# Pacing the embedding gathers on the GpSimd queue with landing waits in the pair-interaction tower

A Trainium2 kernel in raw Bass, reviewed for correctness before it was run.

## The reference

~~~python
import numpy as np
import jax
import jax.numpy as jnp
def _softmax(x, axis=-1):
    return jax.nn.softmax(x, axis=axis)
def _gelu(x):
    return jax.nn.gelu(x, approximate=True)
def _silu(x):
    return jax.nn.silu(x)
def _sigmoid(x):
    return jax.nn.sigmoid(x)
def _layernorm(x, axis=-1, eps=1e-05):
    m = jnp.mean(x, axis=axis, keepdims=True)
    v = jnp.var(x, axis=axis, keepdims=True)
    return (x - m) / jnp.sqrt(v + eps)
def _scatter_add(tgt, idx, src, axis=0):
    return tgt.at[idx].add(src)
def _segment_sum(src, seg, n):
    return jax.ops.segment_sum(src, seg, n)
kernel_name = 'mk_dlrm_tower_d1_rec_r8_158832'
def setup_inputs(seed: int=0):
    np.random.seed(seed)
    _w = jnp.asarray
    def _rec_inputs():
        import jax
        import jax.numpy as jnp
        _tk = jax.random.key(seed)
        dense_ctx = jax.random.normal(jax.random.fold_in(_tk, 190), (2048, 16), jnp.float32)
        ids = jnp.stack([jax.random.randint(jax.random.fold_in(_tk, 200 + f), (2048,), 0, v, jnp.int32) for f, v in enumerate([125000, 1000, 12500, 1000, 125000, 1250, 125000, 1250, 1000, 1000, 1000, 1000, 1000, 1000, 1000, 1250, 1250, 12500, 1000, 1000, 1250, 1000, 1000, 1250, 12500, 12500, 12500, 1250, 1000, 1000, 12500, 1250, 12500, 1250, 1250, 1250, 1250, 1250, 1250, 1250])], axis=1)
        tbl_0 = 0.05 * jax.random.normal(jax.random.fold_in(_tk, 500 + 0), (125000, 64), jnp.float32)
        tbl_1 = 0.05 * jax.random.normal(jax.random.fold_in(_tk, 500 + 1), (1000, 64), jnp.float32)
        tbl_2 = 0.05 * jax.random.normal(jax.random.fold_in(_tk, 500 + 2), (12500, 64), jnp.float32)
        tbl_3 = 0.05 * jax.random.normal(jax.random.fold_in(_tk, 500 + 3), (1000, 64), jnp.float32)
        tbl_4 = 0.05 * jax.random.normal(jax.random.fold_in(_tk, 500 + 4), (125000, 64), jnp.float32)
        tbl_5 = 0.05 * jax.random.normal(jax.random.fold_in(_tk, 500 + 5), (1250, 64), jnp.float32)
        tbl_6 = 0.05 * jax.random.normal(jax.random.fold_in(_tk, 500 + 6), (125000, 64), jnp.float32)
        tbl_7 = 0.05 * jax.random.normal(jax.random.fold_in(_tk, 500 + 7), (1250, 64), jnp.float32)
        tbl_8 = 0.05 * jax.random.normal(jax.random.fold_in(_tk, 500 + 8), (1000, 64), jnp.float32)
        tbl_9 = 0.05 * jax.random.normal(jax.random.fold_in(_tk, 500 + 9), (1000, 64), jnp.float32)
        tbl_10 = 0.05 * jax.random.normal(jax.random.fold_in(_tk, 500 + 10), (1000, 64), jnp.float32)
        tbl_11 = 0.05 * jax.random.normal(jax.random.fold_in(_tk, 500 + 11), (1000, 64), jnp.float32)
        tbl_12 = 0.05 * jax.random.normal(jax.random.fold_in(_tk, 500 + 12), (1000, 64), jnp.float32)
        tbl_13 = 0.05 * jax.random.normal(jax.random.fold_in(_tk, 500 + 13), (1000, 64), jnp.float32)
        tbl_14 = 0.05 * jax.random.normal(jax.random.fold_in(_tk, 500 + 14), (1000, 64), jnp.float32)
        tbl_15 = 0.05 * jax.random.normal(jax.random.fold_in(_tk, 500 + 15), (1250, 64), jnp.float32)
        tbl_16 = 0.05 * jax.random.normal(jax.random.fold_in(_tk, 500 + 16), (1250, 64), jnp.float32)
        tbl_17 = 0.05 * jax.random.normal(jax.random.fold_in(_tk, 500 + 17), (12500, 64), jnp.float32)
        tbl_18 = 0.05 * jax.random.normal(jax.random.fold_in(_tk, 500 + 18), (1000, 64), jnp.float32)
        tbl_19 = 0.05 * jax.random.normal(jax.random.fold_in(_tk, 500 + 19), (1000, 64), jnp.float32)
        tbl_20 = 0.05 * jax.random.normal(jax.random.fold_in(_tk, 500 + 20), (1250, 64), jnp.float32)
        tbl_21 = 0.05 * jax.random.normal(jax.random.fold_in(_tk, 500 + 21), (1000, 64), jnp.float32)
        tbl_22 = 0.05 * jax.random.normal(jax.random.fold_in(_tk, 500 + 22), (1000, 64), jnp.float32)
        tbl_23 = 0.05 * jax.random.normal(jax.random.fold_in(_tk, 500 + 23), (1250, 64), jnp.float32)
        tbl_24 = 0.05 * jax.random.normal(jax.random.fold_in(_tk, 500 + 24), (12500, 64), jnp.float32)
        tbl_25 = 0.05 * jax.random.normal(jax.random.fold_in(_tk, 500 + 25), (12500, 64), jnp.float32)
        tbl_26 = 0.05 * jax.random.normal(jax.random.fold_in(_tk, 500 + 26), (12500, 64), jnp.float32)
        tbl_27 = 0.05 * jax.random.normal(jax.random.fold_in(_tk, 500 + 27), (1250, 64), jnp.float32)
        tbl_28 = 0.05 * jax.random.normal(jax.random.fold_in(_tk, 500 + 28), (1000, 64), jnp.float32)
        tbl_29 = 0.05 * jax.random.normal(jax.random.fold_in(_tk, 500 + 29), (1000, 64), jnp.float32)
        tbl_30 = 0.05 * jax.random.normal(jax.random.fold_in(_tk, 500 + 30), (12500, 64), jnp.float32)
        tbl_31 = 0.05 * jax.random.normal(jax.random.fold_in(_tk, 500 + 31), (1250, 64), jnp.float32)
        tbl_32 = 0.05 * jax.random.normal(jax.random.fold_in(_tk, 500 + 32), (12500, 64), jnp.float32)
        tbl_33 = 0.05 * jax.random.normal(jax.random.fold_in(_tk, 500 + 33), (1250, 64), jnp.float32)
        tbl_34 = 0.05 * jax.random.normal(jax.random.fold_in(_tk, 500 + 34), (1250, 64), jnp.float32)
        tbl_35 = 0.05 * jax.random.normal(jax.random.fold_in(_tk, 500 + 35), (1250, 64), jnp.float32)
        tbl_36 = 0.05 * jax.random.normal(jax.random.fold_in(_tk, 500 + 36), (1250, 64), jnp.float32)
        tbl_37 = 0.05 * jax.random.normal(jax.random.fold_in(_tk, 500 + 37), (1250, 64), jnp.float32)
        tbl_38 = 0.05 * jax.random.normal(jax.random.fold_in(_tk, 500 + 38), (1250, 64), jnp.float32)
        tbl_39 = 0.05 * jax.random.normal(jax.random.fold_in(_tk, 500 + 39), (1250, 64), jnp.float32)
        _rk = jax.random.fold_in(_tk, 7)
        W_top1 = 0.0354441 * jax.random.normal(jax.random.fold_in(_tk, 801), (796, 512), jnp.float32)
        W_top2 = 0.0441942 * jax.random.normal(jax.random.fold_in(_tk, 802), (512, 256), jnp.float32)
        W_top3 = 0.0625 * jax.random.normal(jax.random.fold_in(_tk, 803), (256, 1), jnp.float32)
        b_top1 = jnp.zeros((512,), jnp.float32)
        b_top2 = jnp.zeros((256,), jnp.float32)
        return (dense_ctx, ids, tbl_0, tbl_1, tbl_2, tbl_3, tbl_4, tbl_5, tbl_6, tbl_7, tbl_8, tbl_9, tbl_10, tbl_11, tbl_12, tbl_13, tbl_14, tbl_15, tbl_16, tbl_17, tbl_18, tbl_19, tbl_20, tbl_21, tbl_22, tbl_23, tbl_24, tbl_25, tbl_26, tbl_27, tbl_28, tbl_29, tbl_30, tbl_31, tbl_32, tbl_33, tbl_34, tbl_35, tbl_36, tbl_37, tbl_38, tbl_39, W_top1, b_top1, W_top2, b_top2, W_top3)
    dense_ctx, ids, tbl_0, tbl_1, tbl_2, tbl_3, tbl_4, tbl_5, tbl_6, tbl_7, tbl_8, tbl_9, tbl_10, tbl_11, tbl_12, tbl_13, tbl_14, tbl_15, tbl_16, tbl_17, tbl_18, tbl_19, tbl_20, tbl_21, tbl_22, tbl_23, tbl_24, tbl_25, tbl_26, tbl_27, tbl_28, tbl_29, tbl_30, tbl_31, tbl_32, tbl_33, tbl_34, tbl_35, tbl_36, tbl_37, tbl_38, tbl_39, W_top1, b_top1, W_top2, b_top2, W_top3 = _rec_inputs()
    def _L0_rec_setup():
        import jax, jax.numpy as jnp
        import numpy as np
        def _pair_indices(num_fields):
            i_idx, j_idx = np.triu_indices(num_fields, k=1)
            return (jnp.asarray(i_idx), jnp.asarray(j_idx))
        key = jax.random.key(seed)
        k1, k2 = jax.random.split(key)
        B, F, D = (256, 40, 64)
        P = F * (F - 1) // 2
        x = jax.random.normal(k1, (B, F, D), dtype=jnp.float32)
        W = jax.random.normal(k2, (P, D, D), dtype=jnp.float32) * (1.0 / np.sqrt(D))
        return {'x': x, 'W': W}
    _L0_rec_all = _L0_rec_setup()
    _L0_rec_in = {k: v for k, v in _L0_rec_all.items() if k in ('W',)}
    del _L0_rec_all
    return {'dense_ctx': dense_ctx, 'ids': ids, 'tbl_0': tbl_0, 'tbl_1': tbl_1, 'tbl_2': tbl_2, 'tbl_3': tbl_3, 'tbl_4': tbl_4, 'tbl_5': tbl_5, 'tbl_6': tbl_6, 'tbl_7': tbl_7, 'tbl_8': tbl_8, 'tbl_9': tbl_9, 'tbl_10': tbl_10, 'tbl_11': tbl_11, 'tbl_12': tbl_12, 'tbl_13': tbl_13, 'tbl_14': tbl_14, 'tbl_15': tbl_15, 'tbl_16': tbl_16, 'tbl_17': tbl_17, 'tbl_18': tbl_18, 'tbl_19': tbl_19, 'tbl_20': tbl_20, 'tbl_21': tbl_21, 'tbl_22': tbl_22, 'tbl_23': tbl_23, 'tbl_24': tbl_24, 'tbl_25': tbl_25, 'tbl_26': tbl_26, 'tbl_27': tbl_27, 'tbl_28': tbl_28, 'tbl_29': tbl_29, 'tbl_30': tbl_30, 'tbl_31': tbl_31, 'tbl_32': tbl_32, 'tbl_33': tbl_33, 'tbl_34': tbl_34, 'tbl_35': tbl_35, 'tbl_36': tbl_36, 'tbl_37': tbl_37, 'tbl_38': tbl_38, 'tbl_39': tbl_39, 'W_top1': W_top1, 'b_top1': b_top1, 'W_top2': W_top2, 'b_top2': b_top2, 'W_top3': W_top3, 'L0_rec_W': _L0_rec_in['W']}
def reference(dense_ctx, ids, tbl_0, tbl_1, tbl_2, tbl_3, tbl_4, tbl_5, tbl_6, tbl_7, tbl_8, tbl_9, tbl_10, tbl_11, tbl_12, tbl_13, tbl_14, tbl_15, tbl_16, tbl_17, tbl_18, tbl_19, tbl_20, tbl_21, tbl_22, tbl_23, tbl_24, tbl_25, tbl_26, tbl_27, tbl_28, tbl_29, tbl_30, tbl_31, tbl_32, tbl_33, tbl_34, tbl_35, tbl_36, tbl_37, tbl_38, tbl_39, W_top1, b_top1, W_top2, b_top2, W_top3, L0_rec_W):
    import jax
    import jax.numpy as jnp
    def _L0_rec_ref(x, W):
        import jax, jax.numpy as jnp
        import numpy as np
        def _pair_indices(num_fields):
            i_idx, j_idx = np.triu_indices(num_fields, k=1)
            return (jnp.asarray(i_idx), jnp.asarray(j_idx))
        B, F, D = x.shape
        i_idx, j_idx = _pair_indices(F)
        vi = x[:, i_idx, :]
        vj = x[:, j_idx, :]
        viW = jnp.einsum('bpd,pde->bpe', vi, W)
        out = jnp.einsum('bpe,bpe->bp', viW, vj)
        return out
    e = jnp.stack([tbl_0[ids[:, 0]], tbl_1[ids[:, 1]], tbl_2[ids[:, 2]], tbl_3[ids[:, 3]], tbl_4[ids[:, 4]], tbl_5[ids[:, 5]], tbl_6[ids[:, 6]], tbl_7[ids[:, 7]], tbl_8[ids[:, 8]], tbl_9[ids[:, 9]], tbl_10[ids[:, 10]], tbl_11[ids[:, 11]], tbl_12[ids[:, 12]], tbl_13[ids[:, 13]], tbl_14[ids[:, 14]], tbl_15[ids[:, 15]], tbl_16[ids[:, 16]], tbl_17[ids[:, 17]], tbl_18[ids[:, 18]], tbl_19[ids[:, 19]], tbl_20[ids[:, 20]], tbl_21[ids[:, 21]], tbl_22[ids[:, 22]], tbl_23[ids[:, 23]], tbl_24[ids[:, 24]], tbl_25[ids[:, 25]], tbl_26[ids[:, 26]], tbl_27[ids[:, 27]], tbl_28[ids[:, 28]], tbl_29[ids[:, 29]], tbl_30[ids[:, 30]], tbl_31[ids[:, 31]], tbl_32[ids[:, 32]], tbl_33[ids[:, 33]], tbl_34[ids[:, 34]], tbl_35[ids[:, 35]], tbl_36[ids[:, 36]], tbl_37[ids[:, 37]], tbl_38[ids[:, 38]], tbl_39[ids[:, 39]]], axis=1)
    z = _L0_rec_ref(e, L0_rec_W)
    z = z.reshape(z.shape[0], -1)
    h = jnp.concatenate([z, dense_ctx], axis=1)
    h = jnp.maximum(h @ W_top1 + b_top1, 0.0)
    h = jnp.maximum(h @ W_top2 + b_top2, 0.0)
    y = h @ W_top3
    return y
_drawn_inputs = setup_inputs
def setup_inputs(seed=0):
    import zlib
    import numpy as np
    out = dict(_drawn_inputs(seed))
    spreads = {'b_top1': (0.0, 0.1), 'b_top2': (0.0, 0.1)}
    factors = {}
    for name, (base, spread) in spreads.items():
        noise = np.random.default_rng([zlib.crc32(name.encode()), seed]).standard_normal(out[name].shape)
        drawn = base * np.exp(spread * noise) if base else spread * noise
        out[name] = jnp.asarray(drawn.astype(out[name].dtype))
    for name, factor in factors.items():
        out[name] = (out[name] * factor).astype(out[name].dtype)
    return out
~~~

## The kernel before

This version passed the check below.

~~~python
import concourse.bass as bass
from concourse import mybir
from contextlib import ExitStack
BATCH, FIELDS, DIM = 2048, 40, 64
PAIRS = FIELDS * (FIELDS - 1) // 2
DENSE, H1, H2 = 16, 512, 256
P = 128
CB = 512
CHUNKS = BATCH // CB
SUB = CB // P
T = FIELDS // 2
FT = 4
FF = 2 * FT
ROW_TILES = []
SUMB = 4
PRING = 8
LAG = 2
UBUF = 3
GRING = 4
SLOT = 10
WRING = 5
ZSTEPS = 32
ZTWO = 2
TSTEPS = T // 2
M1, M2 = H1 // P, H2 // P
TOP_GROUPS = M1 + M2 + 1
TRANSPOSE_LEAD = 3
GATHER_STEPS = 15
def pair(i, j):
    return i * FIELDS - i * (i + 1) // 2 + (j - i - 1)
def make_steps():
    steps, units, n_units = [], [], 0
    for t in range(T):
        cols = [("col", k, t) for k in range(FT if t in ROW_TILES else 0, t)]
        if t in ROW_TILES:
            apart = len(cols) // SUB
            at = n_units
            n_units += FT
            for s in range(SUB):
                steps.append(("row", t, s))
                units.append(at)
                for x in cols[s * apart:(s + 1) * apart if s + 1 < SUB else None]:
                    steps.append(x)
                    units.append(n_units)
                    n_units += 1
        else:
            for x in cols:
                steps.append(x)
                units.append(n_units)
                n_units += 1
        if t % 2:
            steps.append(("half", t - 1))
            units.append(n_units)
            n_units += 1
    return steps, units, n_units
STEPS, UNITS, N_UNITS = make_steps()
N = len(STEPS)
WSLOTS = N_UNITS // SLOT
assert WSLOTS * SLOT == N_UNITS and WSLOTS % WRING == 0
COLUMNS = [n for n, s in enumerate(STEPS) if s[0] != "row"]
ROWS = [n for n, s in enumerate(STEPS) if s[0] == "row"]
BATCHES = len(COLUMNS) // SUMB
assert BATCHES * SUMB == len(COLUMNS)
GROUPS = -(-len(COLUMNS) // ZSTEPS)
GROUP_BATCHES = ZSTEPS // SUMB
ROW_BLOCK = GROUPS if ROWS else None
ZG = GROUPS + (1 if ROWS else 0)
LAST_BLOCK = GROUPS - 1
DENSE_ROW = 96
LASTK = DENSE_ROW + DENSE
H2_BLOCK = 3
def unit_span(n):
    return UNITS[n], UNITS[n] + (FT if STEPS[n][0] == "row" else 1)
for n in range(N):
    lo, hi = unit_span(n)
    assert lo // (WRING * SLOT) == (hi - 1) // (WRING * SLOT)
SLOT_DONE = [max(n for n in range(N) if unit_span(n)[0] < (x + 1) * SLOT and unit_span(n)[1] > x * SLOT)
             for x in range(WSLOTS)]
def z_place(m, h):
    g = m // ZSTEPS
    s = 2 * (m - g * ZSTEPS) + h
    ways = 3 if g == GROUPS - 1 else 4
    return g, s % ways, s // ways
TILES_OF = [z_place(m, h)[:2] for m in range(len(COLUMNS)) for h in (0, 1)]
TOPS = ([(1, m, q, q == ZG - 1) for m in range(M1) for q in range(ZG)] +
        [(2, m, q, q == M1 - 1) for m in range(M2) for q in range(M1)] +
        [(3, 0, q, q == M2 - 1) for q in range(M2)])
def top_group(item):
    layer, m, _, _ = item
    return {1: 0, 2: M1, 3: M1 + M2}[layer] + m
def make_order():
    out = []
    first_need = {}
    for n, s in enumerate(STEPS):
        for t in ((s[1], s[2]) if s[0] == "col" else (s[1],) if s[0] == "row" else (s[1], s[1] + 1)):
            first_need.setdefault(t // 2, n)
    transposes = []
    for c in range(CHUNKS):
        for i in range(TSTEPS):
            need = c * N + first_need[i] - TRANSPOSE_LEAD
            landed = GATHER_STEPS * (c * TSTEPS + i + 1) + 12
            transposes.append((max(min(need, landed) if c else need, c * N - N + 1, i > 0), c, i))
    sums = [(c, j) for c in range(CHUNKS) for j in range(BATCHES)]
    tops = []
    turns = []
    for c in range(CHUNKS):
        for n in range(N):
            while transposes and transposes[0][0] <= c * N + n:
                out.append(("transpose",) + transposes.pop(0)[1:])
            out.append(("pairs", c, n))
            if n in ROWS:
                out.append(("reduce", c, n))
                if n == ROWS[-1]:
                    turns.append((c * N + n + LAG, c))
            while turns and turns[0][0] <= c * N + n:
                out.append(("turn", turns.pop(0)[1]))
            while sums and sums[0][0] * N + COLUMNS[sums[0][1] * SUMB + SUMB - 1] + LAG <= c * N + n:
                at, j = sums.pop(0)
                out.append(("sum", at, j))
                if j == BATCHES - 1 or (j + 1) % GROUP_BATCHES == 0:
                    out.append(("copy z", at, j // GROUP_BATCHES))
                if j == BATCHES - 1:
                    tops = [("top", at, x) for x in TOPS]
                elif tops:
                    for _ in range(2 if tops[0][2][0] == 1 else 1):
                        if tops:
                            out.append(tops.pop(0))
    for _, c in turns:
        out.append(("turn", c))
    for at, j in sums:
        out.append(("sum", at, j))
        if j == BATCHES - 1 or (j + 1) % GROUP_BATCHES == 0:
            out.append(("copy z", at, j // GROUP_BATCHES))
    out += [("top", CHUNKS - 1, x) for x in TOPS]
    return out
ORDER = make_order()
USES = [o for o in ORDER if o[0] in ("pairs", "transpose", "turn")]
BUFFER = {o: i % UBUF for i, o in enumerate(USES)}
BEFORE = {o: USES[i - UBUF] if i >= UBUF else None for i, o in enumerate(USES)}
Z_COPIES = [(o[1], o[2] if o[0] == "copy z" else ROW_BLOCK) for o in ORDER if o[0] in ("copy z", "turn")]
Z_COPY = {x: i + 1 for i, x in enumerate(Z_COPIES)}
def pair_tower(nc, ids, tables, w_pairs, dense, w1, b1, w2, b2, w3, y):
    f32 = mybir.dt.float32
    i32, u32 = mybir.dt.int32, mybir.dt.uint32
    ALU = mybir.AluOpType
    ACT = mybir.ActivationFunctionType
    ctx = ExitStack()
    with ctx:
        def sb(name, shape, dt=f32):
            return ctx.enter_context(nc.sbuf_tensor(name, shape, dt))
        def sem(name):
            return ctx.enter_context(nc.semaphore(name))
        weights = sb("weights", [P, WRING * SLOT * P])
        index = sb("index", [P, CHUNKS * SUB * FIELDS], i32)
        first_fields = sb("first_fields", [P, 2, SUB, FF * DIM])
        gathered = sb("gathered", [P, GRING, SUB, P])
        emb = sb("emb", [P, 2 * T, CB])
        prod = sb("prod", [P, PRING, 2, CB])
        row_prod = sb("row_prod", [P, 2, FF * DIM])
        row_sums = sb("row_sums", [P, SUB, P])
        z = sb("z", [P, ZG + ZTWO, CB])
        h1 = sb("h1", [P, M1, CB])
        h2 = z[:, H2_BLOCK:H2_BLOCK + M2, :]
        ysb = sb("ysb", [1, CB])
        w12s = sb("w12s", [P, 2, ZG, P])
        w3s = sb("w3s", [P, M2])
        b1s = sb("b1s", [P, M1])
        b2s = sb("b2s", [P, M2])
        ident = sb("ident", [P, P])
        band = sb("band", [P, 62])
        u = ctx.enter_context(nc.psum_tensor("u", [P, UBUF, 2, CB], f32))
        zacc = ctx.enter_context(nc.psum_tensor("zacc", [P, CB], f32))
        tacc = ctx.enter_context(nc.psum_tensor("tacc", [P, CB], f32))
        index_loaded = sem("index_loaded")
        small_loaded = sem("small_loaded")
        w12_loaded = [sem(f"w12_loaded{i}") for i in (0, 1)]
        dense_loaded = sem("dense_loaded")
        ident_made = sem("ident_made")
        band_made = sem("band_made")
        w_loaded = [sem(f"w_loaded{i}") for i in range(WRING)]
        first_gathered = [sem(f"first_gathered{t}") for t in range(FT)]
        rows_gathered = [sem(f"rows_gathered{i}") for i in range(GRING)]
        rows_transposed = sem("rows_transposed")
        emb_ready = sem("emb_ready")
        rows_reduced = sem("rows_reduced")
        rows_turned = sem("rows_turned")
        u_ready = sem("u_ready")
        prod_ready = sem("prod_ready")
        sums_done = sem("sums_done")
        z_copied = sem("z_copied")
        top_ready = sem("top_ready")
        top_copied = sem("top_copied")
        out_stored = sem("out_stored")
        block = ctx.enter_context(nc.Block())
        def z_block(c, q):
            return z[:, q + (ZG * (c % 2) if q < ZTWO else 0), :]
        def last_accumulator(item):
            return (tacc[:, :], u[:, 0, 0, :], u[:, 0, 1, :])[top_group(item) % 3]
        def accumulator(c, item):
            return tacc[:, :] if c + 1 < CHUNKS else last_accumulator(item)
        def ring_use(c, t):
            return (c * (T - FT) + t - FT) // GRING
        @block.sync
        def _(sp):
            for c in range(CHUNKS):
                for s in range(WSLOTS):
                    if c or s >= WRING:
                        done = c * N + SLOT_DONE[s - WRING] if s >= WRING else (c - 1) * N + SLOT_DONE[s - WRING]
                        sp.wait_ge(u_ready, done + 1)
                    at = s % WRING * SLOT * P
                    sp.dma_start(weights[:, at:at + SLOT * P], w_pairs[s, :, :]).then_inc(w_loaded[s % WRING], 16)
        @block.gpsimd
        def _(pool):
            pool.dma_start(index[:, :], ids).then_inc(index_loaded, 16)
            pool.memset(ident[:, :], 0.0).then_inc(ident_made, 1)
            pool.wait_ge(ident_made, 1)
            pool.affine_select(out=ident[:, :], in_=ident[:, :], compare_op=ALU.not_equal, fill=1.0, base=0,
                               pattern=[[-1, P]], channel_multiplier=1).then_inc(ident_made, 1)
            pool.wait_ge(index_loaded, 16)
            for c in range(CHUNKS):
                for t in range(T):
                    if t < FT:
                        if c >= 2 and ROWS and t == 0:
                            pool.wait_ge(prod_ready, (c - 2) * N + ROWS[-1] + 1)
                        if c >= 2:
                            pool.wait_ge(rows_transposed, (c - 2) * TSTEPS + t // 2 + 1)
                    elif ring_use(c, t):
                        tile = c * (T - FT) + t - FT - GRING
                        pool.wait_ge(rows_transposed,
                                     tile // (T - FT) * TSTEPS + (tile % (T - FT) + FT) // 2 + 1)
                    for e in (0, 1):
                        for s in range(SUB):
                            col = (c * SUB + s) * FIELDS + 2 * t + e
                            if t < FT:
                                to = first_fields[:, c % 2, s, t * P + e * DIM:t * P + (e + 1) * DIM]
                                done = first_gathered[t]
                            else:
                                to = gathered[:, (t - FT) % GRING, s, e * DIM:(e + 1) * DIM]
                                done = rows_gathered[(t - FT) % GRING]
                            pool.indirect_dma_start(
                                out=to, out_offset=None, in_=tables[2 * t + e],
                                in_offset=bass.IndirectOffsetOnAxis(ap=index[:, col:col + 1].bitcast(u32), axis=0),
                            ).then_inc(done, 16)
        @block.scalar
        def _(act):
            act.dma_start(w3s[:, :], w3).then_inc(small_loaded, 16)
            act.dma_start(b1s[:, :], b1).then_inc(small_loaded, 16)
            act.dma_start(b2s[:, :], b2).then_inc(small_loaded, 16)
            def load_w12(b):
                if b % (M1 + M2) < M1:
                    act.dma_start(w12s[:, b % 2, :, :], w1[:, b % (M1 + M2), :, :]).then_inc(w12_loaded[b % 2], 16)
                else:
                    act.dma_start(w12s[:, b % 2, 0:M1, :], w2[:, b % (M1 + M2) - M1, :, :]
                                  ).then_inc(w12_loaded[b % 2], 16)
            load_w12(0)
            load_w12(1)
            def copy_emb(c, i, o):
                act.wait_ge(rows_transposed, c * TSTEPS + i + 1)
                if c >= 2:
                    act.wait_ge(prod_ready, (c - 1) * N)
                nc.scalar.activation(emb[:, c % 2 * T + 2 * i:c % 2 * T + 2 * i + 2, :], u[:, BUFFER[o], :, :],
                                     ACT.Copy).then_inc(emb_ready, 1)
            def copy_z(c, g):
                act.wait_ge(sums_done, c * BATCHES + min((g + 1) * GROUP_BATCHES, BATCHES))
                free_z(c, g)
                rows = DENSE_ROW if g == LAST_BLOCK else P
                nc.scalar.activation(z_block(c, g)[0:rows, :], zacc[0:rows, :], ACT.Copy).then_inc(z_copied, 1)
                if g == 2:
                    act.dma_start(z[DENSE_ROW:LASTK, LAST_BLOCK, :], dense[:, c * CB:(c + 1) * CB]
                                  ).then_inc(dense_loaded, 16)
            def free_z(c, g):
                if c and g >= ZTWO:
                    act.wait_ge(top_ready, (c - 1) * TOP_GROUPS +
                                (TOP_GROUPS if H2_BLOCK <= g < H2_BLOCK + M2 else M1))
            def copy_turned(c, o):
                act.wait_ge(rows_turned, c + 1)
                free_z(c, ROW_BLOCK)
                nc.scalar.activation(z_block(c, ROW_BLOCK), u[:, BUFFER[o], 0, :], ACT.Copy).then_inc(z_copied, 1)
            def copy_top(c, item):
                layer, m, _, _ = item
                group = top_group(item)
                acc = accumulator(c, item)
                act.wait_ge(top_ready, c * TOP_GROUPS + group + 1)
                if layer == 1:
                    if m == 0:
                        act.wait_ge(small_loaded, 3 * 16)
                    ins = nc.scalar.activation(h1[:, m, :], acc, ACT.Relu, bias=b1s[:, m:m + 1])
                elif layer == 2:
                    ins = nc.scalar.activation(h2[:, m, :], acc, ACT.Relu, bias=b2s[:, m:m + 1])
                else:
                    if c:
                        act.wait_ge(out_stored, c * 16)
                    ins = nc.scalar.activation(ysb[:, :], acc[0:1, :], ACT.Copy)
                ins.then_inc(top_copied, 1)
                if group < M1 + M2 and c * (M1 + M2) + group + 2 < CHUNKS * (M1 + M2):
                    load_w12(c * (M1 + M2) + group + 2)
                if layer == 3:
                    act.wait_ge(top_copied, (c + 1) * TOP_GROUPS)
                    act.dma_start(y[:, c * CB:(c + 1) * CB], ysb[:, :]).then_inc(out_stored, 16)
            for o in ORDER:
                if o[0] == "transpose":
                    copy_emb(o[1], o[2], o)
                elif o[0] == "copy z":
                    copy_z(o[1], o[2])
                elif o[0] == "turn":
                    copy_turned(o[1], o)
                elif o[0] == "top" and o[2][3]:
                    copy_top(o[1], o[2])
            act.wait_ge(out_stored, CHUNKS * 16)
        @block.vector
        def _(dve):
            dve.memset(band[:, :], 0.0).then_inc(band_made, 1)
            dve.wait_ge(band_made, 1)
            dve.memset(band[0:DIM, 30:31], 1.0).then_inc(band_made, 1)
            dve.memset(band[DIM:P, 31:32], 1.0).then_inc(band_made, 1)
            def multiply(c, n, o):
                step = STEPS[n]
                products = u[:, BUFFER[o], :, :]
                base = c % 2 * T
                dve.wait_ge(u_ready, c * N + n + 1)
                if step[0] == "row":
                    s = step[2]
                    x = first_fields[:, c % 2, s:s + 1, :].broadcast_to([P, 2, FF * DIM])
                    r = c * len(ROWS) + ROWS.index(n)
                    if r:
                        dve.wait_ge(rows_reduced, r)
                    if n == ROWS[0]:
                        for t in range(FT):
                            dve.wait_ge(first_gathered[t], (c + 1) * 2 * SUB * 16)
                    nc.vector.tensor_tensor(row_prod[:, :, :], products, x, ALU.mult).then_inc(prod_ready, 1)
                    return
                m = COLUMNS.index(n)
                if c or m >= PRING:
                    dve.wait_ge(sums_done, (c * len(COLUMNS) + m - PRING) // SUMB + 1)
                if step[0] == "half":
                    x = emb[:, base + step[1]:base + step[1] + 2, :]
                    t = step[1] + 1
                else:
                    t = step[2]
                    x = emb[:, base + t:base + t + 1, :].broadcast_to([P, 2, CB])
                dve.wait_ge(emb_ready, c * TSTEPS + t // 2 + 1)
                nc.vector.tensor_tensor(prod[:, (c * len(COLUMNS) + m) % PRING, :, :], products, x, ALU.mult
                                        ).then_inc(prod_ready, 1)
            def reduce_rows(c, n):
                dve.wait_ge(prod_ready, c * N + n + 1)
                if c and n == ROWS[0]:
                    dve.wait_ge(rows_turned, c)
                _, t, s = STEPS[n]
                q = 2 * FF * ROW_TILES.index(t)
                nc.vector.tensor_reduce(row_sums[:, s, q:q + 2 * FF].rearrange("p (h f) -> p h f", h=2),
                                        row_prod[:, :, :].rearrange("p h (f e) -> p h f e", f=FF),
                                        axis=mybir.AxisListType.X, op=ALU.add).then_inc(rows_reduced, 1)
            for o in ORDER:
                if o[0] == "pairs":
                    multiply(o[1], o[2], o)
                elif o[0] == "reduce":
                    reduce_rows(o[1], o[2])
        @block.tensor
        def _(pe):
            def buffer_free(o):
                last = BEFORE[o]
                if last is None:
                    return
                if last[0] == "pairs":
                    pe.wait_ge(prod_ready, last[1] * N + last[2] + 1)
                elif last[0] == "transpose":
                    pe.wait_ge(emb_ready, last[1] * TSTEPS + last[2] + 1)
                else:
                    pe.wait_ge(z_copied, Z_COPY[last[1], ROW_BLOCK])
            def transpose_step(c, i, b):
                for h in (0, 1):
                    t = 2 * i + h
                    if t < FT:
                        pe.wait_ge(first_gathered[t], (c + 1) * 2 * SUB * 16)
                    else:
                        pe.wait_ge(rows_gathered[(t - FT) % GRING], (ring_use(c, t) + 1) * 2 * SUB * 16)
                    for s in range(SUB):
                        x = first_fields[:, c % 2, s, t * P:(t + 1) * P] if t < FT else gathered[:, (t - FT) % GRING, s, :]
                        last = nc.tensor.transpose(u[:, b, h, s * P:(s + 1) * P], x, ident[:, :])
                last.then_inc(rows_transposed, 1)
            seen = set()
            def pair_step(c, n, b):
                step = STEPS[n]
                lo, hi = unit_span(n)
                for s in sorted({lo // SLOT, (hi - 1) // SLOT}):
                    if (c, s) not in seen:
                        seen.add((c, s))
                        pe.wait_ge(w_loaded[s % WRING], (c * (WSLOTS // WRING) + s // WRING + 1) * 16)
                base = c % 2 * T
                t = step[2] if step[0] == "col" else step[1] if step[0] == "row" else step[1] + 1
                if (c, "tile", t // 2) not in seen:
                    seen.add((c, "tile", t // 2))
                    pe.wait_ge(emb_ready, c * TSTEPS + t // 2 + 1)
                w = lo % (WRING * SLOT) * P
                for h in (0, 1):
                    half = slice(h * DIM, (h + 1) * DIM)
                    if step[0] == "row":
                        s = step[2]
                        last = nc.tensor.matmul(u[:, b, h, :], emb[half, base + t, s * P:(s + 1) * P],
                                                weights[half, w:w + FT * P], start=True, stop=True)
                    else:
                        x = emb[half, base + step[1] + (h if step[0] == "half" else 0), :]
                        last = nc.tensor.matmul(u[:, b, h, :], weights[half, w:w + P], x, start=True, stop=True)
                last.then_inc(u_ready, 1)
            def sum_step(c, j):
                pe.wait_ge(prod_ready, c * N + COLUMNS[j * SUMB + SUMB - 1] + 1)
                if j % GROUP_BATCHES == 0:
                    g = j // GROUP_BATCHES
                    if g:
                        pe.wait_ge(z_copied, Z_COPY[c, g - 1])
                    elif c:
                        pe.wait_ge(z_copied, Z_COPY[c - 1, GROUPS - 1])
                for m in range(j * SUMB, (j + 1) * SUMB):
                    for h in (0, 1):
                        g, cg, q = z_place(m, h)
                        last = nc.tensor.matmul(zacc[32 * cg:32 * cg + 32, :], band[:, 30 - 2 * q:62 - 2 * q],
                                                prod[:, (c * len(COLUMNS) + m) % PRING, h, :], start=(q == 0),
                                                stop=(g, cg) not in TILES_OF[2 * m + h + 1:])
                last.then_inc(sums_done, 1)
            def turn_rows(c, b):
                pe.wait_ge(rows_reduced, (c + 1) * len(ROWS))
                for s in range(SUB):
                    last = nc.tensor.transpose(u[:, b, 0, s * P:(s + 1) * P], row_sums[:, s, :], ident[:, :])
                last.then_inc(rows_turned, 1)
            def top_step(c, item):
                layer, m, q, end = item
                acc = accumulator(c, item)
                group = top_group(item)
                if q == 0:
                    if c + 1 < CHUNKS:
                        if c or group:
                            pe.wait_ge(top_copied, c * TOP_GROUPS + group)
                    elif group == 0:
                        pe.wait_ge(top_copied, c * TOP_GROUPS)
                        pe.wait_ge(prod_ready, CHUNKS * N)
                        if ROWS:
                            pe.wait_ge(z_copied, Z_COPY[c, ROW_BLOCK])
                    elif layer == 1:
                        if group == 3:
                            pe.wait_ge(top_copied, c * TOP_GROUPS + 1)
                    elif m == 0:
                        pe.wait_ge(top_copied, c * TOP_GROUPS + group)
                if layer < 3 and q == 0:
                    b = c * (M1 + M2) + group
                    pe.wait_ge(w12_loaded[b % 2], (b // 2 + 1) * 16)
                if layer == 1 and m == 0:
                    pe.wait_ge(z_copied, Z_COPY[c, q])
                    if q == LAST_BLOCK:
                        pe.wait_ge(dense_loaded, (c + 1) * 16)
                if layer == 1:
                    rows = LASTK if q == LAST_BLOCK else P
                    last = nc.tensor.matmul(acc, w12s[0:rows, m % 2, q, :], z_block(c, q)[0:rows, :],
                                            start=(q == 0), stop=end)
                elif layer == 2:
                    last = nc.tensor.matmul(acc, w12s[:, (M1 + m) % 2, q, :], h1[:, q, :], start=(q == 0), stop=end)
                else:
                    if q == 0:
                        pe.wait_ge(small_loaded, 3 * 16)
                    last = nc.tensor.matmul(acc[0:1, :], w3s[:, q:q + 1], h2[:, q, :], start=(q == 0), stop=end)
                if end:
                    last.then_inc(top_ready, 1)
            pe.wait_ge(ident_made, 2)
            pe.wait_ge(band_made, 3)
            for o in ORDER:
                if o[0] in ("pairs", "transpose", "turn"):
                    buffer_free(o)
                if o[0] == "pairs":
                    pair_step(o[1], o[2], BUFFER[o])
                elif o[0] == "transpose":
                    transpose_step(o[1], o[2], BUFFER[o])
                elif o[0] == "sum":
                    sum_step(o[1], o[2])
                elif o[0] == "turn":
                    turn_rows(o[1], BUFFER[o])
                elif o[0] == "top":
                    top_step(o[1], o[2])
def z_rows():
    out = []
    for m, n in enumerate(COLUMNS):
        s = STEPS[n]
        for h in (0, 1):
            g, c, q = z_place(m, h)
            row = g * P + 32 * c + 2 * q
            if s[0] == "half":
                t = s[1] + h
                out.append((row + 1 - h, pair(2 * t, 2 * t + 1)))
            else:
                out += [(row + e, pair(2 * s[1] + h, 2 * s[2] + e)) for e in (0, 1)]
    for r, t in enumerate(ROW_TILES):
        for h in (0, 1):
            out += [(ROW_BLOCK * P + r * 2 * FF + h * FF + f, pair(f, 2 * t + h)) for f in range(FF)]
    assert sorted(p for _, p in out) == list(range(PAIRS))
    return out
def kernel(**inputs):
    import numpy as np
    import concourse.bacc as bacc
    from concourse.bass_utils import run_bass_kernel_spmd
    nc = bacc.Bacc("TRN2", target_bir_lowering=False, num_devices=1)
    arrays = {}
    def given(name, a):
        a = np.ascontiguousarray(a)
        arrays[name] = a
        return nc.dram_tensor(name, a.shape, mybir.dt.from_np(a.dtype), kind="ExternalInput").ap()
    ids = np.asarray(inputs["ids"])
    ids = given("ids", ids.reshape(CHUNKS * SUB, P, FIELDS).transpose(1, 0, 2).reshape(P, -1))
    tables = [given(f"tbl_{f}", np.asarray(inputs[f"tbl_{f}"])) for f in range(FIELDS)]
    w = np.asarray(inputs["L0_rec_W"])
    w_pairs = np.zeros((2, DIM, N_UNITS, P), w.dtype)
    for n, step in enumerate(STEPS):
        at = UNITS[n]
        for h in (0, 1):
            if step[0] == "half":
                t = step[1] + h
                own = w[pair(2 * t, 2 * t + 1)]
                if h == 0:
                    w_pairs[0, :, at, DIM:] = own
                else:
                    w_pairs[1, :, at, :DIM] = own.T
            elif step[0] == "col":
                for e in (0, 1):
                    w_pairs[h, :, at, e * DIM:(e + 1) * DIM] = w[pair(2 * step[1] + h, 2 * step[2] + e)]
            else:
                for f in range(FF):
                    w_pairs[h, :, at + f // 2, f % 2 * DIM:(f % 2 + 1) * DIM] = w[pair(f, 2 * step[1] + h)].T
    w_pairs = given("w_pairs", w_pairs.reshape(P, WSLOTS, SLOT * P).transpose(1, 0, 2))
    top1 = np.asarray(inputs["W_top1"])
    w1 = np.zeros((ZG * P, H1), top1.dtype)
    for row, p in z_rows():
        w1[row] = top1[p]
    w1[LAST_BLOCK * P + DENSE_ROW:LAST_BLOCK * P + LASTK] = top1[PAIRS:]
    w1 = given("w_top1", w1.reshape(ZG, P, M1, P).transpose(1, 2, 0, 3))
    w2 = given("w_top2", np.asarray(inputs["W_top2"]).reshape(M1, P, M2, P).transpose(1, 2, 0, 3))
    w3 = given("w_top3", np.asarray(inputs["W_top3"]).reshape(M2, P).T)
    b1 = given("b_top1", np.asarray(inputs["b_top1"]).reshape(M1, P).T)
    b2 = given("b_top2", np.asarray(inputs["b_top2"]).reshape(M2, P).T)
    dense = given("dense", np.asarray(inputs["dense_ctx"]).T)
    y = nc.dram_tensor("y", (BATCH, 1), mybir.dt.float32, kind="ExternalOutput").ap()
    pair_tower(nc, ids, tables, w_pairs, dense, w1, b1, w2, b2, w3, y.rearrange("b o -> o b"))
    r = run_bass_kernel_spmd(nc, [arrays], core_ids=[0])
    return r.results[0]["y"]
~~~

## The change

The change limits how many indirect gathers the GpSimd queue has outstanding. A new helper, `landed(c, t, e)`, gives the semaphore and count for half `e` of the tile issued just before tile `t`, stepping back to the last tile of the previous chunk when `t` is 0. Before issuing each half-tile of four gathers, the queue waits for the matching half of the previous tile. Between four and eight gathers therefore stay in flight, while the data flow into the transposes is unchanged.

~~~diff
--- before.py
+++ after.py
@@ -199,8 +199,15 @@
         def accumulator(c, item):
             return tacc[:, :] if c + 1 < CHUNKS else last_accumulator(item)
         def ring_use(c, t):
             return (c * (T - FT) + t - FT) // GRING
+        def landed(c, t, e):
+            if not t:
+                c, t = c - 1, T
+            t -= 1
+            if t < FT:
+                return first_gathered[t], (2 * c + 1 + e) * SUB * 16
+            return rows_gathered[(t - FT) % GRING], (2 * ring_use(c, t) + 1 + e) * SUB * 16
         @block.sync
         def _(sp):
             for c in range(CHUNKS):
                 for s in range(WSLOTS):
@@ -228,8 +235,10 @@
                         tile = c * (T - FT) + t - FT - GRING
                         pool.wait_ge(rows_transposed,
                                      tile // (T - FT) * TSTEPS + (tile % (T - FT) + FT) // 2 + 1)
                     for e in (0, 1):
+                        if c or t:
+                            pool.wait_ge(*landed(c, t, e))
                         for s in range(SUB):
                             col = (c * SUB + s) * FIELDS + 2 * t + e
                             if t < FT:
                                 to = first_fields[:, c % 2, s, t * P + e * DIM:t * P + (e + 1) * DIM]
~~~

## The check

The check is the build for the chip, then a run in the instruction-level simulator with its race detector on. The run must end, and the outputs must be finite and agree with the reference within bounds. The ways it can end:

A. it passes
B. a data race: two accesses to the same memory (SBUF, PSUM or DRAM) that nothing orders, a PSUM bank conflict among them
C. a semaphore race: a wait that different increments can meet, or an increment or clear that is not ordered with a wait and can change what the wait sees
D. deadlock or hang: instructions wait on each other for ever, whether the build finds the cycle, the simulator stops, or the run times out
E. NaN or inf turns up in an output or on the way
F. wrong values: finite, but they differ from the reference by more than the check allows
G. a read of memory that was never written or still holds another tile's data, or an access out of bounds
H. the build refuses the kernel: no space, an operand or instruction that the hardware rules do not allow, or a check of the builder such as low-precision accumulation
I. the chip stops the program with an error

## The review, before the run

The diff adds waits on the GpSimd stream only. No operand, address, weight layout or matmul flag changes, so the risk lies in semaphore counts and in waiting for ever.

**Index arithmetic.** For `t == 0` the helper moves to `(c - 1, T)` and then to tile 19. There `ring_use(c-1, 19) = (16(c-1)+15)//4 = 4(c-1)+3`, on `rows_gathered[3]`, which is the last use of that slot in that chunk. For `t - 1 < FT` the base is chunk `c`, with 8 gathers of 16, so 128 per chunk. The case `c == 0, t == 0` is skipped by `if c or t`. The totals are right: `e = 1` asks for `(2u+2)*64 = 128(u+1)`, and `e = 0` asks for `128u + 64`.

**Deadlock.** Every awaited gather was issued earlier in the same program order. The gathers depend on nothing still to come, so the counts are always reached. The older waits on `rows_transposed` still look four ring tiles back, and PE needs only tiles already issued to get there. No cycle appears.

**Data hazards.** `first_fields` and `gathered` keep their reuse guards through `rows_transposed`. PE still waits for the full `(c + 1) * 2 * SUB * 16` or `(ring_use(c, t) + 1) * 2 * SUB * 16`. Added waits cannot remove an ordering. `u`, `zacc` and `tacc` are untouched, and so are the numerics.

**Semaphore meaning.** This is the doubtful place. Take `c = 0, t = 1, e = 0`. The queue has already issued all eight gathers of tile 0, four for `e = 0` and four for `e = 1`, each with `.then_inc(done, 16)` on the same `first_gathered[0]`.

- The new line `pool.wait_ge(*landed(c, t, e))` waits for 64 of a possible 128.
- Nothing orders tile 0's `e = 1` gathers after its `e = 0` gathers. Tile 0, `e = 1` has no new wait, and for later tiles the wait before `e = 1` concerns the tile before.
- So 64 can be made from any mix of the eight gathers' increments. It does not identify the first four.

The Trainium skill's DMA page says completion is not FIFO per issuing engine, and that two DMAs in flight on one semaphore can fill each other's counts. It advises one semaphore per in-flight slot.

The same partial wait recurs at every later `e = 0`. On `rows_gathered[k]` it is `128u + 64` with up to `128u + 128` already issued. The `e = 1` waits are clean, because they ask for everything issued on that semaphore.

The earlier version never did this. Its gather waits ask for whole multiples of 128. The next use of a semaphore is issued only after PE has consumed the last one, through `rows_transposed`. For example, tile 19 of chunk 0 waits for tile 15 to be transposed, so chunk 1's tile 0 comes after PE's wait on `first_gathered[0]`. `w_loaded` and `w12_loaded` are split by slot, and `small_loaded` is awaited at its full 48.

**Does it matter to values?** No. The ambiguous wait only paces issue, and no consumer trusts it for data. Output would be correct. A detector that checks which increments can satisfy a wait should still object. If it models the GpSimd DMA queue as completing in order, the wait is unambiguous and the run passes; that is the main reason for doubt.

**Least trusted place:** the `e = 0` value `(2 * c + 1 + e) * SUB * 16` and its `rows_gathered` twin. A semaphore per half would remove the ambiguity.

Chances: A 0.31, B 0.02, C 0.61, D 0.02, E 0.00, F 0.01, G 0.01, H 0.01, I 0.01.

Forecast: C

## The result

The version failed with a semaphore race.

~~~text
SemaphoreRace: Pool (I-242) waits for semaphore $112 first_gathered0 >= 64, which can be met by Pool (I-218) (incremented it to 16), Pool (I-221) (incremented it to 32), Pool (I-224) (incremented it to 48), Pool (I-227) (incremented it to 64) and also by Pool (I-230) (incremented it to 80), Pool (I-233) (incremented it to 96), Pool (I-236) (incremented it to 112), Pool (I-239) (incremented it to 128): on hardware the wait may pass after either.
~~~

## The repair

A later version passed the same check. Against the failing version:

~~~diff
--- before.py
+++ after.py
@@ -200,13 +200,13 @@
             return tacc[:, :] if c + 1 < CHUNKS else last_accumulator(item)
         def ring_use(c, t):
             return (c * (T - FT) + t - FT) // GRING
-        def landed(c, t, e):
+        def landed(c, t):
             if not t:
                 c, t = c - 1, T
             t -= 1
             if t < FT:
-                return first_gathered[t], (2 * c + 1 + e) * SUB * 16
-            return rows_gathered[(t - FT) % GRING], (2 * ring_use(c, t) + 1 + e) * SUB * 16
+                return first_gathered[t], (c + 1) * 2 * SUB * 16
+            return rows_gathered[(t - FT) % GRING], (ring_use(c, t) + 1) * 2 * SUB * 16
         @block.sync
         def _(sp):
             for c in range(CHUNKS):
@@ -235,9 +235,9 @@
                         tile = c * (T - FT) + t - FT - GRING
                         pool.wait_ge(rows_transposed,
                                      tile // (T - FT) * TSTEPS + (tile % (T - FT) + FT) // 2 + 1)
+                    if c or t:
+                        pool.wait_ge(*landed(c, t))
                     for e in (0, 1):
-                        if c or t:
-                            pool.wait_ge(*landed(c, t, e))
                         for s in range(SUB):
                             col = (c * SUB + s) * FIELDS + 2 * t + e
                             if t < FT:
~~~

## Which parts matter

Each of these was run through the same check:

- only the part of the repair at lines 208 to 209 (from `return first_gathered[t], (2 * c + 1 + e) * SUB * 16`) of the failing version: passed the check

## Why

**The fault.** For `e = 0` the new helper asks for only half of what the previous tile has already issued on one semaphore. These are its two return lines:

`return first_gathered[t], (2 * c + 1 + e) * SUB * 16`
`return rows_gathered[(t - FT) % GRING], (2 * ring_use(c, t) + 1 + e) * SUB * 16`

Each tile issues eight gathers, four for `e = 0` and four for `e = 1`. All eight end in `.then_inc(done, 16)` on the same `done`, so a tile adds 128. With `e = 0` the helper asks for 64 above the previous total, which can be read as "the first four gathers".

**How the message arises.** Take the start of the GpSimd stream, `c = 0`.

1. At `t = 0`, `if c or t:` is false, so no pacing wait is issued. All eight gathers of tile 0 go out one after another on `first_gathered[0]`. They are the eight incrementers the tool lists, I-218 to I-239, which take the count from 16 to 128 in program order.
2. At `t = 1`, `t < FT` and `c < 2`, so no reuse wait comes first. At `e = 0`, `landed(0, 1, 0)` steps `t` back to 0 and returns `first_gathered[0]` with `(0 + 1 + 0) * 4 * 16 = 64`. This is I-242, `first_gathered0 >= 64`. No other trip asks for that value on that semaphore.
3. Eight increments of 16 may be in flight, and nothing orders the last four after the first four. Any four gathers' worth of increments meets the wait, which is what the tool reports.

Every later `e = 0` wait has the same form: 128 has been issued for the previous tile and 64 of it is awaited. The tool printed only the first one.

The `e = 1` waits ask for the full 128 per use. No gather beyond that use has been issued on the semaphore at that point, so only all eight increments can meet them.

**The repair.** The part that decides is the pair of return lines. They now give `(c + 1) * 2 * SUB * 16` and `(ring_use(c, t) + 1) * 2 * SUB * 16`, the values PE already waits for in `transpose_step`. With only that part applied (lines 208 to 209), the version passed.

In that run the signature still had `e` and the wait still stood inside the `e` loop. The `e = 1` wait therefore repeated the `e = 0` wait, already met. Dropping `e` from the signature and moving the wait above the loop only removes that repeat.

This is a cure. The full count needs all eight gathers of the previous tile, so completion order no longer matters.

It also changes the pacing. The queue now drains a whole tile before issuing the next, so at most eight gathers are outstanding and none remain when a new tile starts. The failing version meant to keep four in flight at that point.

**Not settled.** No timing is shown, so the cost of the full drain is unknown. Splitting each semaphore by half, which would keep the finer pacing, was not run. The runs also do not show whether the unpaced earlier version needed pacing on a chip.

## On a chip

The wait would be loose on a chip: the Trainium skill's DMA page says a SWDGE transfer posts its semaphore counts from 16 engines that finish independently and that in-flight DMAs sharing a semaphore can fill each other's counts, so 64 would not mean that the first four gathers had landed. By the code this harms only the pacing, because PE reads a tile only after the full 128 per use and destinations are still guarded by `rows_transposed`; up to twelve gathers could be unfinished instead of eight. No chip run is shown.

## The review in hindsight

The review forecast C and named the exact wait. The deciding step was to take `c = 0, t = 1, e = 0`, count the eight gathers already issued on `first_gathered[0]`, and see that the wait "waits for 64 of a possible 128" with nothing ordering the second four after the first four. It also separated the clean `e = 1` waits from the ambiguous ones.

It closed the value and deadlock suspicions with code: PE's full-count waits and the `rows_transposed` guards are unchanged, and every awaited gather is issued earlier in the same stream.

Its main doubt was whether the detector treats the GpSimd queue as completing in order. The tool message settles that it does not. The review suggested one semaphore per half; the run of parts shows that asking for the full count in the two return lines is enough to pass the check.

## What to carry to other kernels

When a wait is added for part of a batch of DMAs, count every increment on that semaphore that can have been issued before the wait passes. If the awaited value is less than that total and nothing orders the later transfers after the earlier ones have landed, different mixes of the transfers can meet it, because DMAs from one engine need not complete in issue order. The passing repair waits for the full issued count, with no later increment on that semaphore issued before the wait. Check this even for a wait that only paces issue and guards no data, since the race check objects to it all the same.
